# A change to a kernel

A Trainium2 kernel in raw Bass. Each change is traced through the code before it is run; then its result is given, and at the end why.

## The inputs

From the reference program:

~~~python
kernel_name = 'mk_xattn_ffn_d1_seqx_r4_1ec210'
~~~

The reference program's inputs, by name, type and shape:

~~~text
x: float32 [4, 512, 512]
ctx_512: float32 [4, 1601, 128]
L0_xattn_Wq: float32 [2048, 512]
L0_xattn_w_kc_q: float32 [16, 128, 384]
L0_xattn_w_kc_kv: float32 [16, 128, 128]
L0_xattn_W_qr: float32 [16, 384, 64]
L0_xattn_W_kr: float32 [16, 128, 64]
L0_xattn_Wo: float32 [512, 2048]
L0_ffn_router_w: float32 [512, 8]
L0_ffn_router_b: float32 [8]
L0_ffn_expert_w: float32 [8, 512, 512]
L0_ffn_expert_b: float32 [8, 512]
L0_ffn_proj_w: float32 [512, 512]
L0_ffn_proj_b: float32 [512]
L0_ffn_norm_w: float32 [512]
~~~

## The kernel

This version passes the check below. Parts that the changes do not touch are left out, as marked.

~~~python
from contextlib import ExitStack
import numpy as np
import concourse.bass as bass
from concourse import mybir
F32 = mybir.dt.float32
F32R = mybir.dt.float32r
U32 = mybir.dt.uint32
ACT = mybir.ActivationFunctionType
ALU = mybir.AluOpType
AX = mybir.AxisListType
P = 128
B, S, D = 4, 512, 512
L, C = 1601, 128
H, K, CQ, R = 16, 128, 384, 64
# ... lines 15 to 17 left out
ST = S // P
KD = D // P
QT = CQ // P
# ... lines 21 to 24 left out
NT = B * ST
LN_EPS, RMS_EPS = 1e-5, 1e-6
WQ = D + CQ
PF, PL = 16 * B, 8
class Place:
    def __init__(self, h, n, p):
        self.h, self.n, self.p = h, n, p
    def has(self, d):
        return self.h is None or 0 <= self.h + d < H
def heads_of(eng, b, step):
    n0 = b * H
    for h in (0, 1):
        step(Place(h, n0 + h, h % 2))
# ... lines 38 to 44 stand in the diff
        step(0, p, p, True)
    with eng.Fori(1, H // 2) as i:
        for p in (0, 1):
            step(i, p, i * 2 + p, False)
def build(nc, x, kv, w_first, w_fold, w_score, router_w, router_b, expert_w, expert_b, proj_w,
          proj_b, norm_w, rope_q, rope_k, iota, out):
    with ExitStack() as ctx:
        sem = lambda name: ctx.enter_context(nc.semaphore(name))
        x1_dram = nc.dram_tensor("x1_scratch", (P, NT, D), F32).ap()
        fold_g = nc.dram_tensor("g_scratch", (H, P, CQ), F32).ap()
        fold_o = nc.dram_tensor("wo_scratch", (H, P, D), F32).ap()
        folds_stored = sem("folds_stored")
        x1_stored = sem("x1_stored")
        with ExitStack() as mem:
            fold_weights(nc, mem, sem, w_fold, w_score, fold_g, fold_o, folds_stored)
        with ExitStack() as mem:
            attention(nc, mem, sem, x, kv, w_first, fold_g, fold_o, rope_q, rope_k, folds_stored,
                      x1_dram, x1_stored)
        with ExitStack() as mem:
            experts(nc, mem, sem, x1_dram, x1_stored, router_w, router_b, expert_w, expert_b,
                    proj_w, proj_b, norm_w, iota, out)
def fold_weights(nc, mem, sem, w_fold, w_score, fold_g, fold_o, folds_stored):
    sb = lambda name, shape, dt=F32: mem.enter_context(nc.sbuf_tensor(name, shape, dt))
# ... lines 68 to 70 left out
    bank = [mem.enter_context(nc.psum_tensor(f"fold_ps{i}", [P, 512], F32)) for i in range(4)]
    loaded, made_g, made_o = [sem("fold_loaded0"), sem("fold_loaded1")], sem("made_g"), sem("made_o")
    copied_g, copied_o = sem("copied_g"), sem("copied_o")
    with nc.Block() as block:
# ... lines 75 to 105 left out
        def _(act):
            def step(i, p, n, first):
# ... lines 108 to 113 left out
                act.dma_start(fold_g[bass.ds(n, 1)].rearrange("a p n -> (a p) n"), fold_out[p][:, 0:CQ]).then_inc(folds_stored, 16)
                act.dma_start(fold_o[bass.ds(n, 1)].rearrange("a p n -> (a p) n"), fold_out[p][:, CQ:CQ + D]).then_inc(folds_stored, 16)
            pairs(act, step)
def attention(nc, mem, sem, x, kv, w_first, fold_g, fold_o, rope_q, rope_k, folds_stored, x1_dram,
              x1_stored):
    sb = lambda name, shape, dt=F32: mem.enter_context(nc.sbuf_tensor(name, shape, dt))
# ... lines 120 to 123 left out
    wq = pair("wq", [P, WQ + CQ])
    wo = pair("wo", [P, D])
    qk = pair("qk", [P, S])
    qr = pair("qr", [P, QT, S])
    qc = [pair(f"qc{p}", [P, S]) for p in (0, 1)]
    ctxT = pair("ctxT", [P, S])
    e32 = [sb(f"e32_{p}", [P, L + 1]) for p in (0, 1)]
    x1 = sb("x1", [P, ST, D])
    xn = [sb(f"xn{p}", [P, D]) for p in (0, 1)]
    kv_in = sb("kv_in", [P, LT, C])
    wq_in = sb("wq_in", [P, WQ + CQ])
    wo_in = sb("wo_in", [P, D])
    cos_q = sb("cos_q", [P, QT, S])
    sin_q = sb("sin_q", [P, QT, S])
    straight = sb("straight", [P, QT, S])
# ... lines 139 to 145 stand in the diff
    recip = sb("recip", [P, 2, ST])
    stats = sb("stats", [P, ST, 6])
    mv = sb("mv", [P, ST, 2])
    var = sb("var", [P, ST])
    std = sb("std", [P, ST])
    rstd = sb("rstd", [P, ST])
# ... lines 152 to 156 left out
    psum = lambda name, shape: mem.enter_context(nc.psum_tensor(name, shape, F32))
    score_bank = psum("score_bank", [P, 4, 512])
    turn_bank = [psum(f"turn_bank{i}", [P, 4, P]) for i in (0, 1)]
    ctx_bank = psum("ctx_bank", [P, S])
    item_bank = psum("item_bank", [P, 512])
    tables_in, kv_loaded, krope_in, x_in = sem("tables_in"), sem("kv_loaded"), sem("krope_in"), sem("x_in")
    wq_loaded, wo_loaded = sem("wq_loaded"), sem("wo_loaded")
    ident_zero, ident_ready, pad_ready = sem("ident_zero"), sem("ident_ready"), sem("pad_ready")
    stat_made, var_ready, eps_added, std_ready, rstd_ready, xn_ready = (sem("stat_made"), sem("var_ready"),
        sem("eps_added"), sem("std_ready"), sem("rstd_ready"), sem("xn_ready"))
# ... lines 167 to 179 stand in the diff
    with nc.Block() as block:
        @block.sync
        def _(sp):
            sp.dma_start(cos_q[:], rope_q[0]).then_inc(tables_in, 16)
            sp.dma_start(sin_q[:], rope_q[1]).then_inc(tables_in, 16)
            sp.wait_ge(pad_ready, 1)
            sp.wait_ge(folds_stored, 32 * H)
            one = lambda t, h: t[bass.ds(h, 1)].rearrange("a p n -> (a p) n")
            def load_batch(b, first):
                kv_b = kv[bass.ds(b, 1)]
                if not first:
                    sp.wait_ge(kv_mult, b * 3)
                sp.dma_start(kv_in[:, 0:LT - 1, :], kv_b[:, 0:(LT - 1) * P].rearrange("a (t p) c -> p (a t) c", p=P)).then_inc(kv_loaded, 16)
                sp.dma_start(kv_in[0:LR, LT - 1, :], kv_b[:, (LT - 1) * P:L].rearrange("a p c -> (a p) c")).then_inc(kv_loaded, 16)
                if not first:
                    sp.wait_ge(pv_done, b * 2 * H)
                sp.dma_start(cos_k[:], rope_k[0]).then_inc(krope_in, 16)
                sp.dma_start(sin_k[:], rope_k[1]).then_inc(krope_in, 16)
                if not first:
                    sp.wait_ge(x1_stored, b * 16)
                sp.dma_start(x1[:], x[bass.ds(b, 1)].rearrange("a (t p) d -> p (a t) d", p=P)).then_inc(x_in, 16)
                def load_first(h, free):
                    if free is not None:
                        sp.wait_ge(wq_lo, free)
                    sp.dma_start(wq_in[:, 0:WQ], one(w_first, h)).then_inc(wq_loaded, 16)
                    sp.dma_start(wq_in[:, WQ:WQ + CQ], one(fold_g, h)).then_inc(wq_loaded, 16)
                def load_out(h, free):
                    if free is not None:
                        sp.wait_ge(wo_lo, free)
                    sp.dma_start(wo_in[:], one(fold_o, h)).then_inc(wo_loaded, 16)
                load_first(0, None if first else b * H)
                load_first(1, b * H + 1)
                load_out(0, None if first else b * H)
                with sp.Fori(2, H) as h:
                    load_first(h, b * H + h)
                    load_out(h - 1, b * H + h - 1)
                load_out(H - 1, b * H + H - 1)
            load_batch(0, True)
            with sp.Fori(1, B) as b:
                load_batch(b, False)
        @block.gpsimd
        def _(pool):
            nc.gpsimd.memset(ident[:], 0.0).then_inc(ident_zero, 1)
            nc.gpsimd.memset(kv_in[:, LT - 1, :], 0.0).then_inc(pad_ready, 1)
# ... lines 224 to 236 stand in the diff
                nc.tensor.matmul(out, w[0], xx[0], start=first, stop=False)
                nc.tensor.matmul(out, w[0], xx[1], start=False, stop=False)
                return nc.tensor.matmul(out, w[1], xx[0], start=False, stop=last)
            def chain_a(n):
                pe.wait_ge(wq_lo, n + 1)
                for k in range(KD):
                    w = [t[:, k * P:(k + 1) * P] for t in wq]
                    mm = split_product(item_bank[:], w, [t[:, k, :] for t in xnT], k == 0, k == KD - 1)
                mm.then_inc(qa_ready, 1)
            def chain_b(n, m):
                if m == 0:
                    pe.wait_ge(qa_lo, n + 1)
                else:
                    pe.wait_ge(rope_mult, n * 3 + m)
                w = [t[:, D + m * P:D + (m + 1) * P] for t in wq]
# ... lines 252 to 261 stand in the diff
            def scores(at, t, c):
                lo, width, _ = CHUNKS[c]
                if t == 0 and c == 0:
                    pe.wait_ge(qc_lo, at.n + 1)
                if t > 0 or at.h != 0:
# ... lines 267 to 277 stand in the diff
                mm.then_inc(e_turned, 1)
            def context(n, half, part, first=False):
                out = ctx_bank[:, half * HW:(half + 1) * HW]
                if part == 0:
                    pe.wait_ge(e_lo, n * 16 + (8 * half + 8))
                    if half == 0 and not first:
                        pe.wait_ge(ctx_lo, n)
                kp, ep = ((0, 0), (0, 1), (1, 0))[part]
                for lt in range(LT):
                    rows = min(P, L - lt * P)
                    mm = nc.tensor.matmul(out, kvl[kp][0:rows, lt, :], eT[half][ep][0:rows, lt, :],
# ... lines 289 to 303 stand in the diff
                    for c in range(4):
# ... lines 305 to 321 stand in the diff
                            chain_b(n + 1, 0)
                        if at.has(-1):
                            context(n - 1, 1, 0)
                        if at.has(1):
# ... lines 326 to 344 stand in the diff
                    if g >= 2:
                        pe.wait_ge(pro_lo, b * 8 + (g - 1))
                    if g < 4:
                        pe.wait_ge(xn_ready, b * 4 + (g + 1))
                        for k in range(KD):
                            mm = nc.tensor.transpose(turn_bank[g % 2][:, k, :], xn[g % 2][:, k * P:(k + 1) * P], ident[:])
                    else:
                        if g == 4:
                            pe.wait_ge(kv_roped, b + 1)
                        for i, lt in enumerate(GROUPS[g - 4]):
                            mm = nc.tensor.transpose(turn_bank[g % 2][:, i, :], kv_r[:, lt, :], ident[:])
                    mm.then_inc(pro_turned, 1)
                n0 = b * H
                pe.wait_ge(pro_lo, b * 8 + 8)
                chain_a(n0)
                for m in range(QT):
                    chain_b(n0, m)
                chain_c(n0)
                pe.wait_ge(kv_lo, b + 1)
                heads_of(pe, b, head)
        @block.scalar
        def _(act):
# ... lines 367 to 376 stand in the diff
                half, k = t // 2, len(GROUPS[g])
                rows = P if g < 3 else LR
                if g == 0 and t % 2 == 0 and h != 0:
                    act.wait_ge(pv_done, n * 2 + (half - 1))
                hi(eT[half][0][0:rows, 4 * g:4 * g + k, (t % 2) * P:(t % 2 + 1) * P], turn_bank[g % 2][0:rows, 0:k, :]).then_inc(e_hi, 1)
            def head(at):
                n = at.n
                for t in range(ST):
                    for g in range(4):
                        if t > 0 and at.has(0):
# ... lines 387 to 417 stand in the diff
            with act.Fori(0, B) as b:
                n0 = b * H
                act.wait_ge(eps_added, b + 1)
                nc.scalar.activation(std[:], var[:], ACT.Sqrt).then_inc(std_ready, 1)
                act.wait_ge(wq_loaded, n0 * 32 + 32)
                hi(wq[0][:], wq_in[:]).then_inc(wq_hi, 1)
                for g in range(8):
                    act.wait_ge(pro_turned, b * 8 + (g + 1))
                    if g < 4:
                        hi(xnT[0][:, :, g * P:(g + 1) * P], turn_bank[g % 2][:]).then_inc(pro_hi, 1)
                    else:
                        k = len(GROUPS[g - 4])
                        lo = GROUPS[g - 4][0] * P
                        hi(kvT[0][:, lo:lo + k * P], turn_bank[g % 2][:, 0:k, :].rearrange("p k c -> p (k c)")).then_inc(pro_hi, 1)
                hi(kvl[0][:], kv_r[:]).then_inc(kv_hi, 1)
                act.wait_ge(qa_ready, n0 + 1)
                hi(qk[0][:], item_bank[:]).then_inc(qa_hi, 1)
                for m in range(QT):
                    chain_hi(n0, m)
                act.wait_ge(qc_ready, n0 + 1)
                hi(qc[0][0][:], item_bank[:]).then_inc(qc_hi, 1)
                act.wait_ge(wq_loaded, n0 * 32 + 64)
                hi(wq[0][:], wq_in[:]).then_inc(wq_hi, 1)
                heads_of(act, b, head)
                act.wait_ge(op_done, n0 * 4 + 4 * H)
                act.dma_start(x1_dram[:, bass.ds(b * ST, ST), :], x1[:]).then_inc(x1_stored, 16)
        @block.vector
        def _(dve):
            def low(out, full, high):
                return nc.vector.tensor_tensor(out, full, f32(high), ALU.subtract)
# ... lines 448 to 464 stand in the diff
                rows = P if g < 3 else LR
                cols = slice((t % 2) * P, (t % 2 + 1) * P)
                low(eT[half][1][0:rows, 4 * g:4 * g + k, cols], turn_bank[g % 2][0:rows, 0:k, :],
                    eT[half][0][0:rows, 4 * g:4 * g + k, cols]).then_inc(e_lo, 1)
            def reciprocal(n, p, t):
                dve.wait_ge(exp_done, n * 16 + (4 * t + 4))
                nc.vector.tensor_reduce(rsum[:], sums[:, p, t, :], AX.X, ALU.add).then_inc(sum_done, 1)
                dve.wait_ge(sum_done, n * 4 + (t + 1))
                nc.vector.reciprocal(recip[:, p, t:t + 1], rsum[:]).then_inc(recip_done, 1)
            def add_output(n, p, j, first):
# ... lines 475 to 481 stand in the diff
                for t in range(ST):
                    for c, (_, _, width) in enumerate(CHUNKS):
                        if at.has(0):
                            dve.wait_ge(scores_ready, n * 16 + (4 * t + c + 1))
                            nc.vector.tensor_reduce(mx[:, c:c + 1], score_bank[:, c, 0:width], AX.X, ALU.max).then_inc(max_part, 1)
                        if t > 0 and at.has(0):
                            turn_lo(n, t - 1, c)
                        if t == 0 and at.has(-1):
# ... lines 490 to 529 stand in the diff
                dve.wait_ge(x_in, b * 16 + 16)
                for t in range(ST):
                    nc.vector.bn_stats(stats[:, t, :], x1[:, t, :]).then_inc(stat_made, 1)
                dve.wait_ge(stat_made, b * 4 + 4)
                nc.vector.memset(rsum[:], 0.0)
                for t in range(ST):
                    nc.vector.bn_aggr(mv[:, t, :], stats[:, t, :]).then_inc(var_ready, 1)
                dve.wait_ge(var_ready, b * 4 + 4)
                nc.vector.tensor_scalar(var[:], mv[:, :, 1], LN_EPS, None, ALU.add).then_inc(eps_added, 1)
# ... lines 539 to 541 left out
                def norm(t):
                    if t >= 2:
                        dve.wait_ge(pro_turned, b * 8 + (t - 1))
                    nc.vector.tensor_scalar(xn[t % 2][:], x1[:, t, :], mv[:, t, 0:1], rstd[:, t:t + 1],
                                            ALU.subtract, ALU.mult).then_inc(xn_ready, 1)
# ... lines 547 to 551 left out
                nc.vector.tensor_tensor(kv_t[:, :, 0:hc], kv_in[:, :, hc:C], sin_k[:, :, 0:hc], ALU.mult).then_inc(kv_mult, 1)
                nc.vector.tensor_tensor(kv_t[:, :, hc:C], kv_in[:, :, 0:hc], sin_k[:, :, hc:C], ALU.mult).then_inc(kv_mult, 1)
                nc.vector.tensor_tensor(kv_r[:], kv_in[:], cos_k[:], ALU.mult).then_inc(kv_mult, 1)
                dve.wait_ge(kv_mult, b * 3 + 3)
                nc.vector.tensor_tensor(kv_r[:], kv_r[:], kv_t[:], ALU.add).then_inc(kv_roped, 1)
                for g in range(8):
                    dve.wait_ge(pro_hi, b * 8 + (g + 1))
                    if g < 4:
# ... lines 560 to 568 stand in the diff
                        low(kvT[1][:, lo:lo + k * P], turn_bank[g % 2][:, 0:k, :].rearrange("p k c -> p (k c)"),
                            kvT[0][:, lo:lo + k * P]).then_inc(pro_lo, 1)
                dve.wait_ge(kv_hi, b + 1)
                low(kvl[1][:], kv_r[:], kvl[0][:]).then_inc(kv_lo, 1)
                dve.wait_ge(qa_hi, n0 + 1)
                low(qk[1][:], item_bank[:], qk[0][:]).then_inc(qa_lo, 1)
                for m in range(QT):
# ... lines 576 to 583 stand in the diff
    sb = lambda name, shape, dt=F32: mem.enter_context(nc.sbuf_tensor(name, shape, dt))
    pair = lambda name, shape: (sb(name + "_hi", shape, F32R), sb(name + "_lo", shape, F32R))
# ... lines 586 to 590 left out
    stage = [sb(f"stage{i}", [P, 2, D]) for i in (0, 1)]
    eb, pb, nw, rb = sb("eb", [P, E, D]), sb("pb", [P, D]), sb("nw", [P, D]), sb("rb", [P, E])
    rw_in, lane, ident = sb("rw_in", [P, KD, E]), sb("lane", [P, E]), sb("ident2", [P, P])
    x_norm, x_res, z, y = sb("x_norm", [P, D]), sb("x_res", [P, D]), sb("z", [P, D]), sb("y", [P, D])
    hid = [sb(f"hid{i}", [P, D]) for i in (0, 1)]
# ... lines 596 to 605 left out
    psum = lambda name, shape: mem.enter_context(nc.psum_tensor(name, shape, F32))
# ... lines 607 to 613 left out
    s = {name: sem("x_" + name) for name in names}
# ... lines 615 to 618 left out
    with nc.Block() as block:
        @block.sync
        def _(sp):
            everyone = lambda v: v.rearrange("(a n) -> a n", a=1).broadcast_to([P, v.shape[0]])
            sp.dma_start(rw_in[:], router_w).then_inc(s["small_in"], 16)
            sp.dma_start(lane[:], iota).then_inc(s["small_in"], 16)
            sp.dma_start(rb[:], everyone(router_b)).then_inc(s["small_in"], 16)
            sp.dma_start(pb[:], everyone(proj_b)).then_inc(s["small_in"], 16)
            sp.dma_start(nw[:], everyone(norm_w)).then_inc(s["small_in"], 16)
            for e in range(E):
                sp.dma_start(eb[:, e, :], everyone(expert_b[e])).then_inc(s["small_in"], 16)
# ... lines 630 to 644 stand in the diff
            pool.wait_ge(s["id_zero"], 1)
            nc.gpsimd.affine_select(out=ident[:], in_=ident[:], compare_op=ALU.not_equal, fill=1.0, base=0,
                                    pattern=[[-1, P]], channel_multiplier=1).then_inc(s["id_ready"], 1)
            pool.wait_ge(s["small_in"], 16 * (5 + E))
            x1_rows = x1_dram
            out_rows = out.rearrange("b s d -> (b s) d").rearrange("(n p) d -> p n d", p=P)
            one = lambda v, n: v[:, bass.ds(n, 1)].rearrange("p a d -> p (a d)")
            def store(n):
                pool.wait_ge(s["fin_ready"], n + 1)
                pool.wait_ge(s["res_in"], n * 16 + 16)
                nc.gpsimd.tensor_tensor(y[:], y[:], x_res[:], ALU.add).then_inc(s["out_ready"], 1)
                pool.wait_ge(s["out_ready"], n + 1)
                pool.dma_start(one(out_rows, n), y[:]).then_inc(s["out_stored"], 16)
            pool.wait_ge(s["z_ready"], 1)
            nc.gpsimd.tensor_tensor(z_res[0][:], z[:], pb[:], ALU.add).then_inc(s["res_ready"], 1)
            pool.dma_start(x_res[:], x1_rows[:, 0, :]).then_inc(s["res_in"], 16)
            pool.wait_ge(s["z_ready"], 2)
            nc.gpsimd.tensor_tensor(z_res[1][:], z[:], pb[:], ALU.add).then_inc(s["res_ready"], 1)
            with pool.Fori(0, NT // 2 - 1) as i:
                for p in (0, 1):
                    n = i * 2 + p
                    store(n)
                    pool.dma_start(x_res[:], one(x1_rows, n + 1)).then_inc(s["res_in"], 16)
                    pool.wait_ge(s["z_ready"], n + 3)
# ... lines 669 to 674 left out
        def _(pe):
            def split_product(out_ap, w, xx, first, last):
                nc.tensor.matmul(out_ap, w[0], xx[0], start=first, stop=False)
                nc.tensor.matmul(out_ap, w[0], xx[1], start=False, stop=False)
                return nc.tensor.matmul(out_ap, w[1], xx[0], start=False, stop=last)
            def turn(bank, src, done):
                for k in range(KD):
                    mm = nc.tensor.transpose(bank[:, k, :], src[:, k * P:(k + 1) * P], ident[:])
                mm.then_inc(done, 1)
# ... lines 684 to 687 left out
            def turn_z(n):
                pe.wait_ge(s["z_ready"], n + 1)
# ... lines 690 to 693 left out
            def tile(at):
                n, p = at.n, at.p
                for e in range(E):
# ... lines 697 to 700 left out
                            pe.wait_ge(s["hid_added"], n * E + (e - 3))
                        over_width(hid_bank[e % 4][:], zT[p], lambda k: [t[:, e * KD + k, :] for t in ew], s["hid_ready"])
# ... lines 703 to 709 stand in the diff
                            pe.wait_ge(s["w_lo"], PIECES)
                        pe.wait_ge(s["comb_lo"], n)
# ... lines 712 to 718 left out
            heads_of(pe, 0, tile)
        @block.scalar
        def _(act):
            def hi(out_ap, in_):
                return nc.scalar.activation(out_ap, in_, ACT.Copy)
            def z_root(n):
                act.wait_ge(s["z_var"], n + 1)
                nc.scalar.activation(std, var, ACT.Sqrt).then_inc(s["z_std"], 1)
            def z_high(n, p):
                act.wait_ge(s["z_turned"], n + 1)
                hi(zT[p][0][:], z_bank[:]).then_inc(s["z_hi"], 1)
            def ratio_of(n):
                act.wait_ge(s["diff_ready"], n + 1)
                nc.scalar.activation(ratio, diff, ACT.Exp).then_inc(s["ratio_ready"], 1)
            def tile(at):
                n, p = at.n, at.p
                for e in range(E):
# ... lines 736 to 760 stand in the diff
                act.wait_ge(s[f"stage_in{t % 2}"], 16 * (t // 2 + 1))
                hi(w[0][:, 2 * r:2 * r + 2, :], stage[t % 2][:]).then_inc(s["w_hi"], 1)
            heads_of(act, 0, tile)
        @block.vector
        def _(dve):
            def low(out_ap, full, high):
                return nc.vector.tensor_tensor(out_ap, full, f32(high), ALU.subtract)
            def z_stats(n):
                dve.wait_ge(s["xn_in"], n * 16 + 16)
                nc.vector.bn_stats(stats, x_norm[:]).then_inc(s["z_stat"], 1)
                dve.wait_ge(s["z_stat"], n + 1)
                nc.vector.memset(col(56), 0.0)
                nc.vector.bn_aggr(mv, stats).then_inc(s["z_mv"], 1)
                dve.wait_ge(s["z_mv"], n + 1)
                nc.vector.tensor_scalar(var, small[:, 7:8], LN_EPS, None, ALU.add).then_inc(s["z_var"], 1)
            def z_norm(n):
                dve.wait_ge(s["z_std"], n + 1)
                nc.vector.reciprocal(rstd, std).then_inc(s["z_rstd"], 1)
                dve.wait_ge(s["z_rstd"], n + 1)
                dve.wait_ge(s["z_turned"], n)
                dve.wait_ge(s["res_ready"], n)
                nc.vector.tensor_scalar(z[:], x_norm[:], small[:, 6:7], rstd, ALU.subtract, ALU.mult).then_inc(s["z_ready"], 1)
# ... lines 783 to 798 left out
            def weigh(n, p):
# ... lines 800 to 807 left out
                nc.vector.scalar_tensor_tensor(full_w[p][:], hot2, w2, hot1, ALU.mult, ALU.add).then_inc(s["weights_ready"], 1)
            def combine(at, e):
# ... lines 810 to 812 left out
                if e == 0:
                    dve.wait_ge(s["weights_ready"], n + 1)
                    nc.vector.tensor_scalar(comb[p][:], hid[0][:], w, None, ALU.mult).then_inc(s["comb_step"], 1)
                else:
                    dve.wait_ge(s["comb_step"], n * E + e)
                    nc.vector.scalar_tensor_tensor(comb[p][:], hid[e % 2][:], w, comb[p][:], ALU.mult, ALU.add).then_inc(s["comb_step"], 1)
            def tile(at):
                n, p = at.n, at.p
                for e in range(E):
                    if at.has(0):
                        dve.wait_ge(s["hid_ready"], n * E + (e + 1))
                        if at.h != 0 or e >= 2:
                            dve.wait_ge(s["comb_step"], n * E + (e - 1))
                        nc.vector.tensor_tensor(hid[e % 2][:], hid_bank[e % 4][:], eb[:, e, :], ALU.add).then_inc(s["hid_added"], 1)
# ... lines 827 to 838 stand in the diff
                        dve.wait_ge(s["projected"], n)
                        dve.wait_ge(s["res_ready"], n)
                        if at.has(-2):
                            dve.wait_ge(s["out_stored"], n * 16 - 16)
                        nc.vector.tensor_tensor(y[:], proj_bank[:], z_res[1 - p][:], ALU.add).then_inc(s["y_ready"], 1)
# ... lines 844 to 852 stand in the diff
                        nc.vector.reciprocal(rrms, rms).then_inc(s["rrms_ready"], 1)
                        dve.wait_ge(s["rrms_ready"], n)
                        nc.vector.scalar_tensor_tensor(y[:], y[:], rrms, nw[:], ALU.mult, ALU.mult).then_inc(s["fin_ready"], 1)
                if at.has(0):
                    combine(at, E - 1)
            dve.wait_ge(s["rw_hi"], 1)
            low(rw[1][:], rw_in[:], rw[0][:]).then_inc(s["rw_lo"], 1)
# ... lines 860 to 865 stand in the diff
                w, r = piece(t)
                dve.wait_ge(s["w_hi"], t + 1)
                low(w[1][:, 2 * r:2 * r + 2, :], stage[t % 2][:], w[0][:, 2 * r:2 * r + 2, :]).then_inc(s["w_lo"], 1)
            heads_of(dve, 0, tile)
# ... lines 870 to 873 left out
def _layout(inputs):
    a = {k: np.asarray(v) for k, v in inputs.items()}
    order = np.r_[0:128, 192:320, 128:192, 320:384]
    wq = a["L0_xattn_Wq"].reshape(H, K, KD, P).transpose(0, 3, 2, 1).reshape(H, P, D)
    w_first = np.concatenate([wq, a["L0_xattn_w_kc_q"][:, :, order]], axis=2)
    wo = a["L0_xattn_Wo"].reshape(D, H, K).transpose(1, 2, 0)
# ... lines 880 to 909 left out
~~~

## The check

Each version is built for the chip and then run in the instruction-level simulator with its race detector on. The run must end, and the outputs must be finite and agree with the reference within bounds. A version can fail by a data race, a semaphore race, a deadlock, NaN or inf, wrong values, a read of memory that it has not written, or a refusal by the build. The simulator fills memory that was never written with NaN and refuses most reads of bytes that still belong to an earlier tile.

## Change 1, to the kernel above

~~~diff
--- before.py
+++ after.py
@@ -38,7 +38,7 @@
     with eng.Fori(1, H // 2 - 1) as i:
         for p in (0, 1):
             step(Place(None, n0 + i * 2 + p, p))
-    for h in range(H - 2, H + 2):
+    for h in range(H - 2, H + 1):
         step(Place(h, n0 + h, h % 2))
 def pairs(eng, step):
     for p in (0, 1):
@@ -139,7 +139,6 @@
     turned_q = sb("turned_q", [P, QT, S])
     ident = sb("ident", [P, P])
     mx = sb("mx", [P, 4])
-    mrow = sb("mrow", [P, 1])
     nmax = sb("nmax", [P, 2, ST])
     sums = sb("sums", [P, 2, ST, 4])
     rsum = sb("rsum", [P, 1])
@@ -167,13 +166,13 @@
     kv_mult, kv_roped, kv_hi, kv_lo = sem("kv_mult"), sem("kv_roped"), sem("kv_hi"), sem("kv_lo")
     pro_turned, pro_hi, pro_lo = sem("pro_turned"), sem("pro_hi"), sem("pro_lo")
     wq_hi, wq_lo, wo_hi, wo_lo = sem("wq_hi"), sem("wq_lo"), sem("wo_hi"), sem("wo_lo")
-    scores_ready, max_part, max_row, nmax_ready = sem("scores_ready"), sem("max_part"), sem("max_row"), sem("nmax_ready")
+    scores_ready, max_part, nmax_ready = sem("scores_ready"), sem("max_part"), sem("nmax_ready")
     exp_done, sum_done, recip_done = sem("exp_done"), sem("sum_done"), sem("recip_done")
     e_turned, e_hi, e_lo = sem("e_turned"), sem("e_hi"), sem("e_lo")
     pv_done, ctx_hi, ctx_lo = sem("pv_done"), sem("ctx_hi"), sem("ctx_lo")
     qa_ready, qa_hi, qa_lo = sem("qa_ready"), sem("qa_hi"), sem("qa_lo")
-    qb_ready, rope_mult, rope_sum, rope_sum2 = sem("qb_ready"), sem("rope_mult"), sem("rope_sum"), sem("rope_sum2")
-    rope_hi, rope_lo, rope_lo2 = sem("rope_hi"), sem("rope_lo"), sem("rope_lo2")
+    qb_ready, rope_mult, rope_sum = sem("qb_ready"), sem("rope_mult"), sem("rope_sum")
+    rope_hi, rope_lo = sem("rope_hi"), sem("rope_lo")
     qc_ready, qc_hi, qc_lo = sem("qc_ready"), sem("qc_hi"), sem("qc_lo")
     op_ready, op_done = sem("op_ready"), sem("op_done")
     f32 = lambda ap: ap.bitcast(F32)
@@ -224,13 +223,39 @@
             pool.wait_ge(ident_zero, 1)
             nc.gpsimd.affine_select(out=ident[:], in_=ident[:], compare_op=ALU.not_equal, fill=1.0, base=0,
                                     pattern=[[-1, P]], channel_multiplier=1).then_inc(ident_ready, 1)
-            with pool.Fori(0, B * H) as n:
-                for m in (0, 1):
-                    pool.wait_ge(rope_mult, n * 3 + 2)
-                    nc.gpsimd.tensor_tensor(straight[:, m, :], straight[:, m, :], turned_q[:, m, :], ALU.add).then_inc(rope_sum, 1)
-                for m in (0, 1):
-                    pool.wait_ge(rope_hi, n * 3 + m + 1)
-                    nc.gpsimd.tensor_tensor(qr[1][:, m, :], straight[:, m, :], f32(qr[0][:, m, :]), ALU.subtract).then_inc(rope_lo, 1)
+            def low(out, full, high):
+                return nc.gpsimd.tensor_tensor(out, full, f32(high), ALU.subtract)
+            def first_low(n):
+                pool.wait_ge(wq_hi, n + 1)
+                low(wq[1][:], wq_in[:], wq[0][:]).then_inc(wq_lo, 1)
+            def rope(n, m):
+                pool.wait_ge(rope_mult, n * 3 + max(2, m + 1))
+                nc.gpsimd.tensor_tensor(straight[:, m, :], straight[:, m, :], turned_q[:, m, :], ALU.add).then_inc(rope_sum, 1)
+            def rope_low(n, m):
+                pool.wait_ge(rope_hi, n * 3 + (m + 1))
+                low(qr[1][:, m, :], straight[:, m, :], qr[0][:, m, :]).then_inc(rope_lo, 1)
+            def head(at):
+                n = at.n
+                if at.has(-1):
+                    pool.wait_ge(wo_hi, n)
+                    low(wo[1][:], wo_in[:], wo[0][:]).then_inc(wo_lo, 1)
+                if at.has(1):
+                    rope(n + 1, 0)
+                    rope(n + 1, 1)
+                    rope_low(n + 1, 0)
+                    rope_low(n + 1, 1)
+                    rope(n + 1, 2)
+                    rope_low(n + 1, 2)
+                if at.has(2):
+                    first_low(n + 2)
+            with pool.Fori(0, B) as b:
+                n0 = b * H
+                first_low(n0)
+                for m in range(QT):
+                    rope(n0, m)
+                    rope_low(n0, m)
+                first_low(n0 + 1)
+                heads_of(pool, b, head)
         @block.tensor
         def _(pe):
             def split_product(out, w, xx, first, last):
@@ -252,10 +277,9 @@
                 split_product(item_bank[:], w, [t[:] for t in qk], True, True).then_inc(qb_ready, 1)
             def chain_c(n):
                 pe.wait_ge(rope_mult, n * 3 + 3)
-                pe.wait_ge(rope_lo, n * 2 + 2)
                 for m in range(QT):
-                    if m == 2:
-                        pe.wait_ge(rope_lo2, n + 1)
+                    if m != 1:
+                        pe.wait_ge(rope_lo, n * 3 + max(2, m + 1))
                     w = [t[:, WQ + m * P:WQ + (m + 1) * P] for t in wq]
                     mm = split_product(item_bank[:], w, [t[:, m, :] for t in qr], m == 0, m == QT - 1)
                 mm.then_inc(qc_ready, 1)
@@ -267,11 +291,13 @@
                     pe.wait_ge(exp_done, at.n * 16 + (4 * t + c - 3))
                 q = [w[:, t * P:(t + 1) * P] for w in qc[at.p]]
                 split_product(score_bank[:, c, 0:width], q, [k[:, lo:lo + width] for k in kvT], True, True).then_inc(scores_ready, 1)
-            def turn(n, h, t, g):
+            def turn(n, h, t, g, added=None):
                 if g == 0:
                     pe.wait_ge(exp_done, n * 16 + (4 * t + 4))
                 if not (h == 0 and t == 0 and g < 2):
                     pe.wait_ge(e_lo, n * 16 + (4 * t + g - 1))
+                if added is not None:
+                    pe.wait_ge(op_done, added)
                 for i, lt in enumerate(GROUPS[g]):
                     rows = min(P, L - lt * P)
                     mm = nc.tensor.transpose(turn_bank[g % 2][0:rows, i, :], e32[t % 2][:, lt * P:lt * P + rows], ident[:])
@@ -289,15 +315,17 @@
                                           start=(part == 0 and lt == 0), stop=(part == 2 and lt == LT - 1))
                 if part == 2:
                     mm.then_inc(pv_done, 1)
-            def project(n, j, chain, first=False):
+            def project(at, j):
+                n = at.n - 1
                 if j == 0:
                     pe.wait_ge(wo_lo, n + 1)
                     pe.wait_ge(ctx_lo, n + 1)
-                    if chain:
-                        pe.wait_ge(qc_lo, n + 3)
-                if not (first and j == 0):
-                    pe.wait_ge(op_done, n * 4 + j)
-                split_product(item_bank[:], [t[:, j * P:(j + 1) * P] for t in ctxT], [t[:] for t in wo], True, True).then_inc(op_ready, 1)
+                if at.has(0):
+                    pe.wait_ge(e_lo, at.n * 16 + (8 if j < 2 else 12))
+                elif j >= 2:
+                    pe.wait_ge(op_done, n * 4 + (j - 1))
+                out = turn_bank[j % 2][:].rearrange("p k c -> p (k c)")
+                split_product(out, [t[:, j * P:(j + 1) * P] for t in ctxT], [t[:] for t in wo], True, True).then_inc(op_ready, 1)
             def head(at):
                 n = at.n
                 for t in range(ST):
@@ -305,17 +333,13 @@
                         if at.has(0):
                             scores(at, t, c)
                         if t > 0 and at.has(0):
-                            turn(n, at.h, t - 1, c)
+                            turn(n, at.h, t - 1, c, n * 4 + (c - 3) if t == 3 and c < 2 and at.has(-1) else None)
                         if t == 0 and at.has(-1):
-                            turn(n - 1, None, ST - 1, c)
+                            turn(n - 1, None, ST - 1, c, n * 4 + (c - 5) if c < 2 and at.has(-2) else None)
                     if t == 0:
-                        if at.has(-2):
-                            project(n - 2, 3, False)
                         if at.has(-1):
                             context(n - 1, 0, 2)
                         if at.has(1):
-                            if at.has(-2):
-                                pe.wait_ge(op_done, n * 4 - 4)
                             chain_a(n + 1)
                     if t == 1:
                         if at.has(1):
@@ -326,19 +350,25 @@
                             chain_b(n + 1, 1)
                         if at.has(-1):
                             context(n - 1, 1, 1)
+                    if t == 2:
+                        if at.has(-1):
+                            context(n - 1, 1, 2)
                         if at.has(1):
                             chain_b(n + 1, 2)
-                    if t == 2:
-                        if at.has(-1):
-                            context(n - 1, 1, 2)
+                        if at.has(-1):
+                            project(at, 0)
+                            project(at, 1)
+                    if t == 3:
                         if at.has(1):
                             chain_c(n + 1)
-                    if t == 3:
-                        for j in range(3):
-                            if at.has(-1):
-                                project(n - 1, j, at.has(1), at.h == 1)
-                            if at.has(0) and j < 2:
-                                context(n, 0, j, at.h == 0)
+                        if at.has(0):
+                            context(n, 0, 0, at.h == 0)
+                        if at.has(-1):
+                            project(at, 2)
+                        if at.has(0):
+                            context(n, 0, 1)
+                        if at.has(-1):
+                            project(at, 3)
             pe.wait_ge(ident_ready, 1)
             with pe.Fori(0, B) as b:
                 for g in range(8):
@@ -367,10 +397,7 @@
             def hi(out, in_):
                 return nc.scalar.activation(out, in_, ACT.Copy)
             def chain_hi(n, m):
-                if m < 2:
-                    act.wait_ge(rope_sum, n * 2 + (m + 1))
-                else:
-                    act.wait_ge(rope_sum2, n + 1)
+                act.wait_ge(rope_sum, n * 3 + (m + 1))
                 hi(qr[0][:, m, :], straight[:, m, :]).then_inc(rope_hi, 1)
             def turn_hi(n, h, t, g):
                 act.wait_ge(e_turned, n * 16 + (4 * t + g + 1))
@@ -387,31 +414,33 @@
                             turn_hi(n, at.h, t - 1, g)
                         if t == 0 and at.has(-1):
                             turn_hi(n - 1, None, ST - 1, g)
+                    if t == 2:
+                        if at.has(1):
+                            chain_hi(n + 1, 0)
+                            chain_hi(n + 1, 1)
+                        if at.has(-1):
+                            act.wait_ge(pv_done, n * 2)
+                            hi(ctxT[0][:], ctx_bank[:]).then_inc(ctx_hi, 1)
+                    if t == 3 and at.has(1):
+                        act.wait_ge(qc_ready, n + 2)
+                        hi(qc[1 - at.p][0][:], item_bank[:]).then_inc(qc_hi, 1)
                     if at.has(0):
                         act.wait_ge(nmax_ready, n * 4 + (t + 1))
                         for c, (lo, _, width) in enumerate(CHUNKS):
                             nc.scalar.activation(e32[t % 2][:, lo:lo + width], score_bank[:, c, 0:width], ACT.Exp,
                                                  bias=nmax[:, at.p, t:t + 1],
                                                  accum_out=sums[:, at.p, t, c:c + 1]).then_inc(exp_done, 1)
-                    if t == 0 and at.has(1):
-                        act.wait_ge(qa_ready, n + 2)
-                        hi(qk[0][:], item_bank[:]).then_inc(qa_hi, 1)
-                    if t == 1:
+                    if t == 0:
                         if at.has(-1):
                             act.wait_ge(wo_loaded, n * 16)
                             if at.has(-2):
                                 act.wait_ge(op_ready, n * 4 - 4)
                             hi(wo[0][:], wo_in[:]).then_inc(wo_hi, 1)
                         if at.has(1):
-                            for m in range(QT):
-                                chain_hi(n + 1, m)
-                    if t == 2:
-                        if at.has(-1):
-                            act.wait_ge(pv_done, n * 2)
-                            hi(ctxT[0][:], ctx_bank[:]).then_inc(ctx_hi, 1)
-                        if at.has(1):
-                            act.wait_ge(qc_ready, n + 2)
-                            hi(qc[1 - at.p][0][:], item_bank[:]).then_inc(qc_hi, 1)
+                            act.wait_ge(qa_ready, n + 2)
+                            hi(qk[0][:], item_bank[:]).then_inc(qa_hi, 1)
+                    if t == 2 and at.has(1):
+                        chain_hi(n + 1, 2)
                     if t == 3 and at.has(2):
                         act.wait_ge(wq_loaded, n * 32 + 96)
                         hi(wq[0][:], wq_in[:]).then_inc(wq_hi, 1)
@@ -448,17 +477,13 @@
             def chain_rope(n, m, first=False):
                 dve.wait_ge(qb_ready, n * 3 + (m + 1))
                 if m == 0 and not first:
-                    dve.wait_ge(rope_lo, n * 2)
+                    dve.wait_ge(rope_lo, n * 3)
                 nc.vector.tensor_tensor(straight[:, m, :], item_bank[:], cos_q[:, m, :], ALU.mult)
                 if m < 2:
                     nc.vector.tensor_tensor(turned_q[:, 1 - m, :], item_bank[:], sin_q[:, m, :], ALU.mult).then_inc(rope_mult, 1)
                 else:
                     nc.vector.tensor_tensor(turned_q[64:P, m, :], item_bank[0:64, :], sin_q[0:64, m, :], ALU.mult)
                     nc.vector.tensor_tensor(turned_q[0:64, m, :], item_bank[64:P, :], sin_q[64:P, m, :], ALU.mult).then_inc(rope_mult, 1)
-                    dve.wait_ge(rope_mult, n * 3 + 3)
-                    nc.vector.tensor_tensor(straight[:, m, :], straight[:, m, :], turned_q[:, m, :], ALU.add).then_inc(rope_sum2, 1)
-                    dve.wait_ge(rope_hi, n * 3 + 3)
-                    low(qr[1][:, m, :], straight[:, m, :], qr[0][:, m, :]).then_inc(rope_lo2, 1)
             def turn_lo(n, t, g):
                 dve.wait_ge(e_hi, n * 16 + (4 * t + g + 1))
                 half, k = t // 2, len(GROUPS[g])
@@ -475,7 +500,8 @@
                 dve.wait_ge(op_ready, n * 4 + (j + 1))
                 if not first:
                     dve.wait_ge(op_done, n * 4 + (j - 3))
-                nc.vector.scalar_tensor_tensor(x1[:, j, :], item_bank[:], recip[:, p, j:j + 1], x1[:, j, :],
+                out = turn_bank[j % 2][:].rearrange("p k c -> p (k c)")
+                nc.vector.scalar_tensor_tensor(x1[:, j, :], out, recip[:, p, j:j + 1], x1[:, j, :],
                                                ALU.mult, ALU.add).then_inc(op_done, 1)
             def head(at):
                 n = at.n
@@ -490,40 +516,33 @@
                             turn_lo(n - 1, ST - 1, c)
                     if at.has(0):
                         dve.wait_ge(max_part, n * 16 + (4 * t + 4))
-                        nc.vector.tensor_reduce(mrow[:], mx[:], AX.X, ALU.max).then_inc(max_row, 1)
-                        dve.wait_ge(max_row, n * 4 + (t + 1))
-                        nc.vector.tensor_scalar(nmax[:, at.p, t:t + 1], mrow[:], -1.0, None, ALU.mult).then_inc(nmax_ready, 1)
+                        nc.vector.tensor_reduce(nmax[:, at.p, t:t + 1], mx[:], AX.X, ALU.max, negate=True).then_inc(nmax_ready, 1)
                     if t > 0 and at.has(0):
                         reciprocal(n, at.p, t - 1)
                     if t == 0 and at.has(-1):
                         reciprocal(n - 1, 1 - at.p, ST - 1)
-                    if t == 0:
-                        if at.has(-2):
-                            add_output(n - 2, at.p, 3, at.h == 2)
-                        if at.has(1):
-                            dve.wait_ge(qa_hi, n + 2)
-                            low(qk[1][:], item_bank[:], qk[0][:]).then_inc(qa_lo, 1)
-                    if t == 1:
-                        if at.has(-1):
-                            dve.wait_ge(wo_hi, n)
-                            low(wo[1][:], wo_in[:], wo[0][:]).then_inc(wo_lo, 1)
-                        if at.has(1):
-                            for m in range(QT):
-                                chain_rope(n + 1, m)
+                    if t == 0 and at.has(1):
+                        dve.wait_ge(qa_hi, n + 2)
+                        low(qk[1][:], item_bank[:], qk[0][:]).then_inc(qa_lo, 1)
+                    if t == 1 and at.has(1):
+                        chain_rope(n + 1, 0)
+                        chain_rope(n + 1, 1)
                     if t == 2:
                         if at.has(-1):
                             dve.wait_ge(ctx_hi, n)
                             low(ctxT[1][:], ctx_bank[:], ctxT[0][:]).then_inc(ctx_lo, 1)
                         if at.has(1):
+                            chain_rope(n + 1, 2)
+                        if at.has(-1):
+                            add_output(n - 1, 1 - at.p, 0, at.h == 1)
+                            add_output(n - 1, 1 - at.p, 1, at.h == 1)
+                    if t == 3:
+                        if at.has(1):
                             dve.wait_ge(qc_hi, n + 2)
                             low(qc[1 - at.p][1][:], item_bank[:], qc[1 - at.p][0][:]).then_inc(qc_lo, 1)
-                    if t == 3:
-                        if at.has(-1):
-                            for j in range(3):
-                                add_output(n - 1, 1 - at.p, j, at.h == 1)
-                        if at.has(2):
-                            dve.wait_ge(wq_hi, n + 3)
-                            low(wq[1][:], wq_in[:], wq[0][:]).then_inc(wq_lo, 1)
+                        if at.has(-1):
+                            add_output(n - 1, 1 - at.p, 2, at.h == 1)
+                            add_output(n - 1, 1 - at.p, 3, at.h == 1)
             dve.wait_ge(tables_in, 32)
             with dve.Fori(0, B) as b:
                 n0 = b * H
@@ -560,9 +579,6 @@
                         low(xnT[1][:, :, g * P:(g + 1) * P], turn_bank[g % 2][:], xnT[0][:, :, g * P:(g + 1) * P]).then_inc(pro_lo, 1)
                         if g < 2:
                             norm(g + 2)
-                        if g == 3:
-                            dve.wait_ge(wq_hi, n0 + 1)
-                            low(wq[1][:], wq_in[:], wq[0][:]).then_inc(wq_lo, 1)
                     else:
                         k = len(GROUPS[g - 4])
                         lo = GROUPS[g - 4][0] * P
@@ -576,8 +592,6 @@
                     chain_rope(n0, m, True)
                 dve.wait_ge(qc_hi, n0 + 1)
                 low(qc[0][1][:], item_bank[:], qc[0][0][:]).then_inc(qc_lo, 1)
-                dve.wait_ge(wq_hi, n0 + 2)
-                low(wq[1][:], wq_in[:], wq[0][:]).then_inc(wq_lo, 1)
                 heads_of(dve, b, head)
 def experts(nc, mem, sem, x1_dram, x1_stored, router_w, router_b, expert_w, expert_b, proj_w, proj_b,
             norm_w, iota, out):
@@ -630,15 +644,19 @@
             x1_rows = x1_dram
             sp.wait_ge(x1_stored, 16 * B)
             sp.dma_start(x_norm[:], x1_rows[:, 0, :]).then_inc(s["xn_in"], 16)
+            def load_norm(n):
+                sp.wait_ge(s["z_ready"], n)
+                sp.dma_start(x_norm[:], x1_rows[:, bass.ds(n, 1)].rearrange("p a d -> p (a d)")).then_inc(s["xn_in"], 16)
             for t in range(PIECES):
+                if t == 2:
+                    load_norm(1)
                 if t >= 2:
                     sp.wait_ge(s["w_lo"], t - 1)
                 src = expert_w[t // 2, :, (t % 2) * 2:(t % 2) * 2 + 2, :] if t < E * KD // 2 else \
                     proj_w[:, (t - E * KD // 2) * 2:(t - E * KD // 2) * 2 + 2, :]
                 sp.dma_start(stage[t % 2][:], src).then_inc(s[f"stage_in{t % 2}"], 16)
-            with sp.Fori(1, NT) as n:
-                sp.wait_ge(s["z_ready"], n)
-                sp.dma_start(x_norm[:], x1_rows[:, bass.ds(n, 1)].rearrange("p a d -> p (a d)")).then_inc(s["xn_in"], 16)
+            with sp.Fori(2, NT) as n:
+                load_norm(n)
         @block.gpsimd
         def _(pool):
             nc.gpsimd.memset(ident[:], 0.0).then_inc(s["id_zero"], 1)
@@ -703,7 +721,7 @@
                     if e == 1 and at.has(-1):
                         pe.wait_ge(s["comb_step"], n * E)
                         turn(comb_bank, comb[1 - p], s["comb_turned"])
-                    if e == 2 and at.has(1):
+                    if e == 1 and at.has(1):
                         turn_z(n + 1)
                     if e == 3 and at.has(-1):
                         if at.h == 1:
@@ -736,25 +754,26 @@
                     if at.has(0):
                         act.wait_ge(s["hid_added"], n * E + (e + 1))
                         nc.scalar.activation(hid[e % 2][:], hid[e % 2][:], ACT.Silu).then_inc(s["act_done"], 1)
-                    if e == 0 and at.has(1):
-                        z_root(n + 1)
                     if e == 1 and at.has(-1):
                         act.wait_ge(s["comb_turned"], n)
                         hi(combT[0][:], comb_bank[:]).then_inc(s["comb_hi"], 1)
-                    if e == 3 and at.has(1):
+                    if e == 2 and at.has(1):
                         z_high(n + 1, 1 - p)
                     if e == 4 and at.has(-1):
                         act.wait_ge(s["y_ready"], n)
                         nc.scalar.activation(proj_bank[:], y[:], ACT.Square, accum_out=ss).then_inc(s["squared"], 1)
-                    if e == 5 and at.has(1):
-                        ratio_of(n + 1)
                     if e == 6 and at.has(-1):
                         act.wait_ge(s["ms_ready"], n)
                         nc.scalar.activation(rms, ms, ACT.Sqrt).then_inc(s["rms_ready"], 1)
+                    if e == 6 and at.has(2):
+                        z_root(n + 2)
+                    if e == 6 and at.has(1):
+                        ratio_of(n + 1)
             act.wait_ge(s["small_in"], 16 * (5 + E))
             hi(rw[0][:], rw_in[:]).then_inc(s["rw_hi"], 1)
             z_root(0)
             z_high(0, 0)
+            z_root(1)
             ratio_of(0)
             for t in range(PIECES):
                 w, r = piece(t)
@@ -827,12 +846,10 @@
                         if e >= 1:
                             combine(at, e - 1)
                     if e == 0 and at.has(1):
-                        z_stats(n + 1)
+                        z_norm(n + 1)
                     if e == 1 and at.has(-1):
                         dve.wait_ge(s["comb_hi"], n)
                         low(combT[1][:], comb_bank[:], combT[0][:]).then_inc(s["comb_lo"], 1)
-                    if e == 2 and at.has(1):
-                        z_norm(n + 1)
                     if e == 3 and at.has(1):
                         z_low(n + 1, 1 - p)
                     if e == 4 and at.has(-1):
@@ -844,9 +861,11 @@
                     if e == 5 and at.has(-1):
                         dve.wait_ge(s["squared"], n)
                         nc.vector.tensor_scalar(ms, ss, 1.0 / D, RMS_EPS, ALU.mult, ALU.add).then_inc(s["ms_ready"], 1)
+                    if e == 5 and at.has(2):
+                        z_stats(n + 2)
                     if e == 5 and at.has(1):
                         pick(n + 1)
-                    if e == 6 and at.has(1):
+                    if e == 7 and at.has(1):
                         weigh(n + 1, 1 - p)
                     if e == 7 and at.has(-1):
                         dve.wait_ge(s["rms_ready"], n)
@@ -860,6 +879,7 @@
             z_stats(0)
             z_norm(0)
             z_low(0, 0)
+            z_stats(1)
             pick(0)
             weigh(0, 0)
             for t in range(PIECES):
~~~

### Trace

1. The diff, in order.
- `heads_of`: tail loop H-2..H+1 becomes H-2..H, so h=17 goes.
- `mrow`, `max_row`, `rope_sum2` and `rope_lo2` go.
- Pool: now makes all three rope sums and lows, `wq[1]` and `wo[1]`.
- PE: `chain_c` waits on `rope_lo`; `project` moves from `item_bank` to `turn_bank[j % 2]`; `turn` gains an `op_done` wait; stages reorder.
- ACT: stages move before or after the exps.
- DVE: one reduce with `negate=True`; `add_output` reads `turn_bank` at t=2 and t=3.
- Batch prologue: `wq` lows leave DVE.
- Experts: `x_norm` load, `z_stats`, `z_root`, `z_norm`, `turn_z`, `z_high`, `ratio_of` and `weigh` shift.

2. Is every drain stage reached without h=17? At h=16, `has(-1)` and `has(-2)` hold. PE turns head 15's last t, finishes its contexts, then projects j=0,1 at t=2 and j=2,3 at t=3. DVE adds the same four. `op_done` reaches n0*4+64, the value ACT awaits before storing x1. In the experts, comb, projection, y and fin of tile 15 are all under `has(-1)`. The printed `has(-2)` only guards a wait. Closed for the printed stages.

3. Rope counts. `rope_mult` rises 3 per head. The m=0 sum needs `turned_q[:, 0]`, written by m=1; `max(2, m + 1)` gives 2, 2, 3. `rope_sum`, `rope_hi` and `rope_lo` each rise 3 per head, one engine each. `chain_c` waits `rope_lo` n*3+2 for m=0 and +3 for m=2; m=1 is covered by 2. DVE's reuse of `straight` waits `rope_lo, n * 3`. For a batch's first head that wait is skipped, but DVE had already awaited `qc_hi` of the old head, which follows its `chain_c`. ACT's rewrite of `qr[0]` follows its own `qc_ready` wait in the previous t=3. Holds.

4. Is there a cycle at t=2? ACT now awaits `rope_sum` (n+1)*3+1 and +2 before exp(2). Pool makes those sums after DVE's t=1 rope calls and before any `rope_low`. Pool begins with `wait_ge(wo_hi, n)`, which ACT meets at t=0. ACT then needs `pv_done` n*2, from PE's `context(n - 1, 1, 2)`, after scores(2) and turn(1). Those scores wait on exp(1), and the turns on ACT's and DVE's earlier copies. DVE makes `nmax` for t=2 before awaiting `ctx_hi`. Then `chain_b(n+1, 2)` feeds rope 2, Pool sums it, and ACT splits it after exp(2). No cycle.

5. At t=3, ACT awaits `qc_ready` n+2 before exp(3). PE reaches `chain_c(n+1)` after scores(3) and turn(2), which need exp(2) and the outputs j=0,1. DVE adds those at t=2. `rope_lo` (n+1)*3+3 follows ACT's post-exp(2) split. DVE makes nmax(3) before awaiting `qc_hi`. Closed.

6. Can `turn_bank` collide? Project j=0,1 waits `e_lo` n*16+8, so both banks' t=1 turns are fully read. The next writes, turn(2) with g=0,1, wait `op_done` n*4-3 and n*4-2: head n-1's j=0,1. Project j=2,3 waits `e_lo` +12. The following turn(n-1, 3) waits `op_done` n*4-5 and n*4-4, head n-2's j=2,3. With n=2 these are 3 and 4, correct. At h=16, `context(n-1,1,0)` already awaited all of head 15's `e_lo`; j=2,3 wait `op_done` for j=0,1. The next batch's transposes wait `xn_ready`, behind x1 stored and reloaded, hence behind every add. The rearranged output is 512 fp32, one bank, as the Trainium skill's PSUM page allows.

7. `item_bank` without the removed waits: `chain_a(n+1)` follows scores at t=0, c=0, which awaited `qc_lo` n+1, the bank's last reader. `chain_b` waits `qa_lo` or `rope_mult`, and `chain_c` waits `rope_mult` +3. Closed.

8. Weights. `first_low(n+2)` waits `wq_hi` n+3; two prologue increments plus one per head agree. ACT's overwrite comes after `qc_ready` n+2, so PE is done with both halves. ACT's `wo` split waits `op_ready` n*4-4, four projections of head n-2; Pool's half follows through `wo_hi`. For SP, head 1's t=3 needs `wq_in` of head 3, behind `load_out(1)`, which needs `wo_lo` 1. Pool gives that at the start of head 1. No cycle. The low halves keep F32R outputs and SBUF operands, legal for GpSimd.

9. `mx` loses `max_row`. May the next reduce overwrite it under the negated reduce? `scores_ready` for (t+1,c) follows `exp_done` of (t,c), which follows `nmax_ready` for t. Across heads the `at.h != 0` case keeps the chain. A max reduce with its result negated equals the old two steps. The Trainium skill does not say whether the builder's reduce takes `negate`; that is residual risk.

10. `ctxT`, `recip` and x1. ACT's `ctxT` write awaits `pv_done` n*2, which on PE is later than all of head n-2's projections; the Trainium skill's TensorE page says matmuls complete in program order. `recip` for n-1, t=3 is made at t=0. `op_ready` comes back through `ctx_lo`, a later DVE completion, so its strict FIFO is joined to a real wait. `add_output` waits n*4+(j-3), the same column's previous add.

11. Experts prologue. SP issues two stage loads, then `load_norm(1)` after `z_ready` 1; DVE's `z_norm(0)` needs only the first load. `z_stats(1)` awaits `xn_in` 32, and ACT's `z_root(1)` follows it. `std` was consumed by `z_norm(0)` before `z_var` 2. Pieces come later on both engines. Closed.

12. Tile loop. In tile n, `z_norm(n+1)` needs the root from tile n-1, e=6, present. Its `res_ready` n+1 needs Pool's store(n-2), so `fin_ready` n-1, made in tile n-1, e=7. `turn_z(n+1)` at e=1 needs `z_ready` n+2, from DVE e=0. `z_bank` was read by `z_low(n)` before that increment. `z_high` at e=2 and `z_low` at e=3 follow. ACT's `zT[1-p]` write follows `hid_added` of tile n, hence PE's tile n-1 reads. `z_stats(n+2)` at e=5 needs `x_norm` n+2, whose load waits `z_ready` n+2. Last trip: tile 13 makes statistics 15, tile 14 normalises it.

13. e=5 to 7: DVE does `ms`, statistics, `pick`; ACT at e=6 does rms, `z_root(n+2)`, `ratio_of(n+1)`; DVE at e=7 weighs, then uses rms. Each producer comes first. `full_w[1-p]` was last read in tile n-1. The `small` column layout and the bodies of `pick` and `weigh` are left out; the mean now lives across both, and `var` across `pick`.

14. No printed access is unordered and no count is off. The riskiest new access is projection into `turn_bank`, closed by `pe.wait_ge(op_done, added)` with `e_lo` 8 and 12. What remains open is `negate` and the unseen columns. The forecast is a pass.

Verdict before the run: it passes the check (chance of passing: 85 in 100).

### Result

The version passed the check.

## Why change 1 passed

A near version deadlocked:

~~~text
DeadlockException: Deadlock detected!
simulate(): machine quiescent with 65 timeline(s) still parked — deadlock:
  core 0 I-4769: parked on SemWait { wait: SyncWait { sync_type: semaphore, id: 163, ant_name: Some("x_w_lo"), wait_mode: sem_ge_imm, wait_value: Some(1), wait_reg: None }, receive_overhead_ns: 0 }
  core 0 I-4827: parked on SemWait { wait: SyncWait { sync_type: semaphore, id: 176, ant_name: Some("x_z_ready"), wait_mode: sem_ge_imm, wait_value: Some(2), wait_reg: None }, receive_overhead_ns: 35 }
[cut]
~~~

From that version to this one:

~~~diff
--- before.py
+++ after.py
@@ -649,8 +649,8 @@
                 sp.dma_start(x_norm[:], x1_rows[:, bass.ds(n, 1)].rearrange("p a d -> p (a d)")).then_inc(s["xn_in"], 16)
             for t in range(PIECES):
+                if t == 2:
+                    load_norm(1)
                 if t >= 2:
                     sp.wait_ge(s["w_lo"], t - 1)
-                if t == 2:
-                    load_norm(1)
                 src = expert_w[t // 2, :, (t % 2) * 2:(t % 2) * 2 + 2, :] if t < E * KD // 2 else \
                     proj_w[:, (t - E * KD // 2) * 2:(t - E * KD // 2) * 2 + 2, :]
~~~

The easiest place to break is the start of the experts block. DVE now runs `z_stats(1)` before the piece loop. That call waits for `xn_in` 32, the second `x_norm` load.

SP makes that load in `load_norm(1)`, placed under `if t == 2:` and ahead of `sp.wait_ge(s["w_lo"], t - 1)`. Its own wait is `z_ready` 1. `z_norm(0)` supplies it and needs only the first load, so the load goes out before any piece is split.

In the near version the `w_lo` wait came first, with value 1 at t=2. The first `w_lo` increment is in DVE's piece loop, after `z_stats(1)`. So SP waited for DVE and DVE waited for a load that SP had not issued. The message shows `x_w_lo` parked at 1, which is SP's wait by its value and place. `x_z_ready` parked at 2 is likely Pool's `pool.wait_ge(s["z_ready"], 2)`: the second `z_norm` is in tile 0, behind the pieces. DVE's wait on `xn_in` is not in the printed part of the message.

The deciding rule comes from the code: each queue meets its waits in program order, and a producer must not sit behind a wait that can be met only by work queued after its own consumer. In attention, the shared `turn_bank` holds through `pe.wait_ge(op_done, added)` and the `e_lo` waits of 8 and 12.

The trace in hindsight. The forecast was right. Step 11 decided it: it puts `load_norm(1)` after two stage loads, behind `z_ready` 1 only, and notes that the pieces come later on both engines. It does not name `w_lo`, the wait that closes the near version's cycle. The pass settles the doubt in steps 9 and 14: the build takes `negate=True` and the values agree. Step 13 rested on the left-out layout of `small` and the left-out bodies of `pick` and `weigh`; the simulator found no fault there. A run on the chip is not run.

To carry over. When a prologue stage that consumes a second load moves ahead of a streaming loop, check that the loading queue issues that load before its first wait on the loop's own progress.
